# A change to a kernel

A Trainium2 kernel in raw Bass for eight cores. Each change is traced through the code before it is run; then its result is given, and at the end why.

## The inputs

From the reference program:

~~~python
kernel_name = 'mk_seq_preln_d1_jaxref_1024_7ed302'
def setup_inputs(seed: int = 0):
    np.random.seed(seed)
    _w = jnp.asarray
    def _L0_attn_setup():
        import jax, jax.numpy as jnp
        import numpy as np
        H = 16
        LN_EPS = 1e-05
        def _layernorm(x, g, b):
            mu = jnp.mean(x, axis=-1, keepdims=True)
            var = jnp.mean(jnp.square(x - mu), axis=-1, keepdims=True)
            return (x - mu) * jax.lax.rsqrt(var + LN_EPS) * g + b
        key = jax.random.key(seed)
        ks = jax.random.split(key, 4)
        B, T, D = (32, 1024, 1024)
        s = 1.0 / np.sqrt(D)
        return {'x': jax.random.normal(ks[0], (B, T, D), dtype=jnp.float32), 'ln_g': jnp.ones((D,), jnp.float32), 'ln_b': jnp.zeros((D,), jnp.float32), 'Wq': jax.random.normal(ks[1], (D, D), dtype=jnp.float32) * s, 'bq': jnp.zeros((D,), jnp.float32), 'Wk': jax.random.normal(ks[2], (D, D), dtype=jnp.float32) * s, 'bk': jnp.zeros((D,), jnp.float32), 'Wv': jax.random.normal(ks[3], (D, D), dtype=jnp.float32) * s, 'bv': jnp.zeros((D,), jnp.float32)}
    _L0_attn_in = _L0_attn_setup()
    def _L0_ffn_setup():
        import jax, jax.numpy as jnp
        import numpy as np
        DIM = 1024
        HIDDEN = 3072
        SCALE = 1.0 / 127.0
        def _dequant(w_int, dtype):
            return w_int.astype(dtype) * jnp.asarray(SCALE, dtype)
        key = jax.random.key(seed)
        k_x, k_g, k_u, k_d = jax.random.split(key, 4)
        x = jax.random.normal(k_x, (4, 2048, DIM), dtype=jnp.float32)
        w_gate = jax.random.randint(k_g, (HIDDEN, DIM), -127, 128, dtype=jnp.int32)
        w_up = jax.random.randint(k_u, (HIDDEN, DIM), -127, 128, dtype=jnp.int32)
        w_down = jax.random.randint(k_d, (DIM, HIDDEN), -127, 128, dtype=jnp.int32)
        return {'x': x, 'w_gate': w_gate, 'w_up': w_up, 'w_down': w_down}
    _L0_ffn_in = _L0_ffn_setup()
    _d = {
        "L0_attn_x": _L0_attn_in["x"],
        "L0_attn_ln_g": _L0_attn_in["ln_g"],
        "L0_attn_ln_b": _L0_attn_in["ln_b"],
        "L0_attn_Wq": _L0_attn_in["Wq"],
        "L0_attn_bq": _L0_attn_in["bq"],
        "L0_attn_Wk": _L0_attn_in["Wk"],
        "L0_attn_bk": _L0_attn_in["bk"],
        "L0_attn_Wv": _L0_attn_in["Wv"],
        "L0_attn_bv": _L0_attn_in["bv"],
        "L0_ffn_w_gate": _L0_ffn_in["w_gate"],
        "L0_ffn_w_up": _L0_ffn_in["w_up"],
        "L0_ffn_w_down": _L0_ffn_in["w_down"],
    }
    _x0 = _d["L0_attn_x"]
    _d["L0_attn_x"] = jax.random.normal(jax.random.fold_in(jax.random.key(seed), 1), (16, 2048, 1024), dtype=_x0.dtype)
    del _x0
    return _d
~~~

## The kernel

This version passes the check below. Parts that the changes do not touch are left out, as marked.

~~~python
import numpy as np
import concourse.bass as bass
import concourse.mybir as mybir
from concourse.bass_utils import run_bass_kernel_spmd
F32 = mybir.dt.float32
BF16 = mybir.dt.bfloat16
I32 = mybir.dt.int32
AF = mybir.ActivationFunctionType
AX = mybir.AxisListType
OP = mybir.AluOpType
NCORES = 8
T = 2048
D = 1024
HID = 3072
NSEQ = 2
TOK = NSEQ * T
NCH = TOK // 128
CPS = T // 128
NDT = D // 128
NHC = HID // 128
NBLK = TOK // 512
NPAIR = NHC // 2
NSB = TOK // 1024
# ... lines 24 to 30 stand in the diff
BSUM = {1: (11, 22, OP.add), 3: (12, 22, OP.subtract), 4: (21, 11, OP.subtract),
        6: (11, 12, OP.add), 7: (21, 22, OP.add)}
APLAIN = {3: 11, 4: 22}
BPLAIN = {2: 11, 5: 22}
APLACE = {1: 0, 2: 1, 5: 2, 6: 3, 7: 4, 3: 5, 4: 6}
BPLACE = {1: 0, 3: 1, 4: 2, 6: 3, 7: 4, 2: 5, 5: 6}
WBLOCK = {11: 5, 22: 6, 12: 7, 21: 8}
class Prog:
# ... lines 39 to 56 left out
    def op(self, eng, fn, *after, signal=True):
        if not signal:
            self.queue[eng].append((_flat(after), fn, None, 0))
            return None
        h, tok = self._bump(self.SIGNAL[eng], 1)
        self.queue[eng].append((_flat(after), fn, h, 1))
        return tok
    def dma(self, eng, sem, out, in_, *after):
        h, tok = self._bump("d_" + sem, 16)
        self.queue[eng].append((_flat(after), lambda e: e.dma_start(out=out, in_=in_), h, 16))
        return tok
# ... lines 68 to 85 left out
def _flat(tokens):
    out = []
    for t in tokens:
        if t is None:
            continue
        if not isinstance(t, tuple) or not isinstance(t[0], str):
            out.extend(_flat(t))
        else:
            out.append(t)
    return out
class Slots:
    def __init__(self, n):
        self.n = n
        self.free = [[] for _ in range(n)]
def build():
    nc = bass.Bass("TRN2", target_bir_lowering=False)
    def din(name, shape, dt=F32):
        return nc.dram_tensor(name, shape, dt, kind="ExternalInput").ap()
    def scratch(name, shape, dt):
        return nc.dram_tensor(name, shape, dt, kind="Internal").ap()
    x_in = din("x", [TOK, D])
    g_in = din("ln_g", [128, NDT])
    b_in = din("ln_b", [128, NDT])
    w_in = {w: din("W" + w, [NDT, 128, D]) for w in "qkv"}
    bq_in = din("bq", [128, NDT])
    bk_in = din("bk", [D])
    bv_in = din("bv", [D])
    wgu_in = din("wgu", [NPAIR, 2, 128, 4 * 512], I32)
    wd_in = din("wd", [NPAIR, 128, 4 * 512], I32)
    ident_in = din("ident", [128, 128])
    out_hbm = nc.dram_tensor("out", [TOK, D], F32, kind="ExternalOutput").ap()
    s_wgu = scratch("s_wgu", [NPAIR, 2, 128, 7 * 512], BF16)
# ... lines 118 to 124 stand in the diff
    s_m = scratch("s_m", [NSEQ, D], F32)
    arena = nc.alloc_sbuf_tensor("arena", [128, 207 * KB], mybir.dt.uint8)
    base = nc.lookup_mloc(arena).addr
    def A(name, shape, dt, kb):
        return nc.alloc_sbuf_tensor_at(name, shape, dt, offset=base + int(kb * KB)).ap()
    ident = A("ident_f", [128, 128], F32, 0)
    ones = A("ones", [128, 128], F32, 0.5)
    identb = A("ident_b", [128, 128], BF16, 1)
    st = A("st", [128, NCH, 12], F32, 1.25)
    st3 = A("st3", [128, NCH, 6], F32, 2.75)
# ... lines 135 to 144 left out
    x0 = A("x0", [128, 2, D], F32, 16.5)
    t0 = A("t0", [128, D], F32, 24.5)
    hl0 = A("hl0", [128, 2, D], BF16, 28.5)
    kst = A("kst", [128, 2, D], F32, 32.5)
    kmax = A("kmax", [128, NSEQ, D], F32, 40.5)
    ek = A("ek", [128, 2, D], F32, 32.5)
    vs = A("vs", [128, 2, D], F32, 40.5)
    esum = A("esum", [128, D], F32, 48.5)
    qc = A("qc", [128, 2, NDT, 128], F32, 24.5)
    rb = A("rb", [128, D], F32, 32.5)
    yt = A("yt", [128, D], F32, 36.5)
    ty = A("ty", [128, D], F32, 40.5)
    nb = A("nb", [128, 4, 512], F32, 44.5)
    nsum = A("nsum", [128, 2, 512], F32, 116.5)
    npr = A("npr", [128, 2, 2, 512], BF16, 120.5)
    wb = [A(f"wb{i}", [128, 9, 512], BF16, kb) for i, kb in enumerate((160.5, 169.5, 16.5))]
    wsl = [A(f"w{i}", [128, 2, NDT, D], BF16, 52.5 + 32 * i) for i in range(2)]
    stage = A("stage", [128, 2, D], F32, 116.5)
    acc = A("acc", [128, D], F32, 124.5)
    xt = A("xt", [128, 8, 2, NDT, 128], BF16, 128.5)
    x1 = A("x1", [128, 2, D], F32, 160.5)
    wkst = A("wkst", [128, NDT, D], F32, 84.5)
    t1 = A("t1", [128, D], F32, 168.5)
    hl1 = A("hl1", [128, 2, D], BF16, 172.5)
    bk_bc = A("bk_bc", [128, D], F32, 176.5)
    bv_bc = A("bv_bc", [128, D], F32, 180.5)
# ... lines 171 to 189 stand in the diff
    pbb = [pb[6 + v].bitcast(BF16) for v in range(2)]
    P = Prog(nc)
    pfree = [[] for _ in range(8)]
    turn = [0]
    def next_bank():
        i = turn[0] % 4
# ... lines 196 to 200 left out
    def group(pairs, *after, bank=None):
        i = next_bank() if bank is None else bank
        tok = None
        for n, (lhsT, rhs) in enumerate(pairs):
            last = n == len(pairs) - 1
            tok = mm(pb[i], lhsT, rhs, n == 0, last, *((list(after) + pfree[i]) if n == 0 else ()),
                     signal=last)
        return i, tok
    def dve(fn, *after):
        return P.op("vector", fn, *after)
    def act(fn, *after):
        return P.op("scalar", fn, *after)
    def pool(fn, *after):
        return P.op("gpsimd", fn, *after)
    xs = Slots(4)
    xtok = {}
    def load_x(c, i):
        xtok[c] = P.dma("sync", f"x{i}", xbuf(i), x_in[c * 128:(c + 1) * 128, :], xs.free[i])
    load_x(0, 0)
    c_id = P.dma("gpsimd", "c0", ident, ident_in[:, :])
    c_g = P.dma("scalar", "c1", g_col, g_in[:, :])
    c_b = P.dma("scalar", "c2", b_col, b_in[:, :])
# ... lines 223 to 225 left out
    def moments(src, dst, i, *after):
        a = dve(lambda e: e.bn_stats(out=bst[:, i, 0:6], in_=src[:, 0:512]), *after, bfree[i])
        b = dve(lambda e: e.bn_stats(out=bst[:, i, 6:12], in_=src[:, 512:1024]))
# ... lines 229 to 232 left out
    def stats(c, i):
# ... lines 234 to 236 left out
        v = dve(lambda e: e.tensor_scalar(out=s[:, 3:4], in0=s[:, 1:2], scalar1=1.0 + EPS,
                                          scalar2=EPS * EPS, op0=OP.mult, op1=OP.add))
        r = act(lambda e: e.activation(out=s[:, 4:6], in_=s[:, 2:4], func=AF.Sqrt), v)
        q = dve(lambda e: e.reciprocal(out=s[:, 6:8], in_=s[:, 4:6]), r)
        n = dve(lambda e: e.tensor_scalar(out=s[:, 8:10], in0=s[:, 6:8], scalar1=s[:, 0:1],
                                          scalar2=-1.0, op0=OP.mult, op1=OP.mult), q)
        o = dve(lambda e: e.tensor_scalar_add(out=s[:, 10:11], in0=s[:, 6:7], scalar1=1.0))
        return n, o
    tbuf = (t0, t1)
    hlbuf = (hl0, hl1)
    tfree = [[], []]
    hlfree = [[], []]
    def normal(src, scale, shift, j, *after):
# ... lines 250 to 257 stand in the diff
        hl = hlbuf[j]
        out = []
        for v in range(2):
            for k in range(NDT):
                tok = P.op("tensor", lambda e, v=v, k=k: e.transpose(
                    pbb[v][:, k * 128:(k + 1) * 128], hl[:, v, k * 128:(k + 1) * 128], identb),
                    *((ready, c_idb, pfree[6 + v]) if k == 0 else ()), signal=k == NDT - 1)
            flat = dst[:, v].rearrange("p a b -> p (a b)")
            if v == 0:
                m = act(lambda e, flat=flat, v=v: e.copy(flat, pbb[v]), tok, *after)
            else:
                m = dve(lambda e, flat=flat, v=v: e.tensor_copy(out=flat, in_=pbb[v]), tok, *after)
            pfree[6 + v] = [m]
            out.append(m)
        hlfree[j] = [tok]
        return out
    stg = Slots(2)
# ... lines 275 to 277 left out
    def weight_pair(w, slot, k, buf, ld):
        hi = act(lambda e: e.activation(out=wsl[slot][:, 0, k, :], in_=buf, func=AF.Copy,
                                        scale=g_col[:, k:k + 1]), ld, c_g, wfree[slot])
        lo = dve(lambda e: e.scalar_tensor_tensor(out=wsl[slot][:, 1, k, :], in0=buf,
                                                  scalar=g_col[:, k:k + 1], in1=wsl[slot][:, 0, k, :],
                                                  op0=OP.mult, op1=OP.subtract), hi)
        wtok[w].append(lo)
# ... lines 285 to 300 left out
        stg.free[i] = [wtok[w][-1]]
    wsum = {}
    wtok = {w: [] for w in "qkv"}
    def bias_row(w, dst, src, banks=(None, None)):
# ... lines 305 to 324 left out
        pfree[i] = [m]
        accfree = [tok]
        return m
    def project(w, slot, tile, h, *after, bank=None):
        hs = slice(h * 512, (h + 1) * 512)
        pairs = []
        for k in range(NDT):
            for a, b in ((0, 0), (0, 1), (1, 0)):
                pairs.append((tile[:, a, k, :], wsl[slot][:, b, k, hs]))
        return group(pairs, wtok[w][-1], *after, bank=bank)
    wbs = Slots(3)
# ... lines 336 to 339 left out
    NPIECE = 3 * NPAIR
    def piece_load(n):
        i = n % 3
        src = wgu_in[n // 2, n % 2] if n < 2 * NPAIR else wd_in[n - 2 * NPAIR]
        wbl[n] = P.dma("gpsimd", f"wb{i}", wb[i][:, 5:9, :].rearrange("p a b -> p (a b)"), src, wbs.free[i])
    def piece_sum(n):
        buf = wb[n % 3]
        sums, place = (ASUM, APLACE) if n < 2 * NPAIR else (BSUM, BPLACE)
        wbsum[n] = [dve(lambda e, m=m, a=a, b=b, op=op: e.tensor_tensor(
            out=buf[:, place[m], :], in0=buf[:, WBLOCK[a], :], in1=buf[:, WBLOCK[b], :], op=op),
            wbl[n], wbs.free[n % 3]) for m, (a, b, op) in sums.items()]
    def piece_store(n):
        i = n % 3
        if n < 2 * NPAIR:
            t = P.dma("sync", f"wbs{i}", s_wgu[n // 2, n % 2], wb[i][:, 0:7, :].rearrange("p a b -> p (a b)"),
                      wbsum[n])
            wgu_st[n] = t
        else:
            t = P.dma("sync", f"wbs{i}", s_wd[:, :, n - 2 * NPAIR, :].transpose([1, 0, 2]), wb[i][:, 0:7, :],
# ... lines 359 to 371 stand in the diff
    c_bk = None
    def prep_a(c):
        sready[c] = stats(c, c % 4)
    def prep_b(c):
        s = st[:, c, :]
        a, nready[c] = normal(xbuf(c % 4), s[:, 7:8], s[:, 9:10], c % 2, sready[c][0])
        xs.free[c % 4] = [a]
    def prep_c(c):
        i = c % 8
        xready[c] = turned(c % 2, nready[c], xt[:, i], xts.free[i])
        xstore[c] = P.dma("gpsimd", f"xst{i}", s_xT[c],
                          xt[:, i].rearrange("p v a b -> p (v a b)"), xready[c])
    def max_done(s):
        out = []
        for h in range(2):
            i = next_bank()
            for j in range(4):
                k = 4 * h + j
                tok = P.op("tensor", lambda e, i=i, j=j, k=k: e.transpose(
                    pb[i][:, j * 128:(j + 1) * 128], kmax[:, s, k * 128:(k + 1) * 128], ident),
                    *((kmtok[s], c_id, pfree[i]) if j == 0 else ()), signal=j == 3)
            m = dve(lambda e, i=i, h=h: e.tensor_reduce(
                out=mcol[:, s, 4 * h:4 * h + 4], in_=pb[i].rearrange("p (a b) -> p a b", b=128),
                axis=AX.X, op=OP.max), tok)
            pfree[i] = [m]
            out.append(m)
        i = next_bank()
        tr = P.op("tensor", lambda e, i=i: e.transpose(pb[i][0:NDT, 0:128], mcol[:, s, :], ident),
                  out, pfree[i])
        m = dve(lambda e, i=i: e.tensor_copy(out=mrow[:, s, :], in_=pb[i][0:NDT, 0:128]), tr)
        pfree[i] = [m]
        d = P.dma("sync", f"mst{s}", s_m[s].rearrange("(k p) -> k p", p=128), mrow[:, s, :], m)
# ... lines 404 to 446 left out
    for c in range(NCH):
        s, i = divmod(c, CPS)[0], c % 8
        if c + 4 < NCH:
            load_x(c + 4, c % 4)
        if 1 <= c and c + 2 < NCH:
# ... lines 452 to 454 left out
        for h in range(2):
            hs = slice(h * 512, (h + 1) * 512)
            pi, tok = early[c][h] if c in early else project("k", 0, xt[:, i], h, xready[c])
            m = dve(lambda e, pi=pi, hs=hs, c=c: e.tensor_add(
                out=kst[:, c % 2, hs], in0=pb[pi], in1=bk_bc[:, hs]), tok, c_bk, kfree[c % 2])
            pfree[pi] = [m]
            ev.append(m)
            if h == 0 and 2 <= c and c + 1 < NCH:
                prep_c(c + 1)
        xts.free[i] = [tok, xstore[c]]
# ... lines 465 to 470 left out
                out=kmax[:, s, :], in0=kmax[:, s, :], in1=kst[:, c % 2, :]), ev, kmtok[s])
        kstore[c] = P.dma("gpsimd", f"kst{c % 2}", s_k[c * 128:(c + 1) * 128, :], kst[:, c % 2, :], ev)
        kfree[c % 2] = [kstore[c], kmtok[s]]
        if 2 <= c < 2 + NDT:
            weight_tile("v", 1, c - 2)
        if c == 2 + NDT:
# ... lines 477 to 488 stand in the diff
    estok = None
# ... lines 490 to 502 stand in the diff
        a = dve(lambda e: e.tensor_sub(out=kl[:, i, :], in0=kl[:, i, :], in1=m_bc[:, s, :]),
                klk[c], mbc[s])
        b = act(lambda e: e.activation(out=ek[:, j, :], in_=kl[:, i, :], func=AF.Exp), a, ekfree[j])
        kls.free[i] = [b]
        if c % CPS == 0:
# ... lines 508 to 511 left out
    def attend(c):
        s, j = c // CPS, c % 2
        b0 = 4 + 2 * s
        for p in range(NDT):
            tok = mm(pb[b0 + p // 4][:, (p % 4) * 128:(p % 4 + 1) * 128],
                     ek[:, j, p * 128:(p + 1) * 128], vs[:, j, p * 128:(p + 1) * 128],
                     c % CPS == 0 and p % 4 == 0, c % CPS == CPS - 1,
                     *((ekready[c][0], vready[c], pfree[b0], pfree[b0 + 1]) if p == 0 else ()),
# ... lines 520 to 525 left out
    def sums_done(s):
        nonlocal esfree
        i = next_bank()
        for p in range(NDT):
            tok = mm(pb[i][:, p:p + 1], esum[:, p * 128:(p + 1) * 128], ones[:, 0:1], True, True,
                     *((estok, c_ones, pfree[i]) if p == 0 else ()), signal=p == NDT - 1)
        esfree = [tok]
        r = dve(lambda e: e.reciprocal(out=rk[:, s, :], in_=pb[i][:, 0:NDT]), tok)
        pfree[i] = [r]
        rkready[s] = r
    def attend_done(s, last):
# ... lines 537 to 539 left out
        for n in range(2):
            for q in range(2):
                ps = slice(64 * q, 64 * q + 64)
                m = dve(lambda e, n=n, q=q, ps=ps: e.tensor_tensor(
                    out=att[ps, s, 4 * n:4 * n + 4, 64 * q:64 * q + 64],
                    in0=pb[b0 + n][ps, :].rearrange("p (a b) -> p a b", b=128)[:, :, 64 * q:64 * q + 64],
                    in1=rk[ps, s, 4 * n:4 * n + 4].unsqueeze(2).to_broadcast([64, 4, 64]),
                    op=OP.mult), r, last, c_att)
# ... lines 548 to 557 stand in the diff
        wbs.free[i] = kend
    piece_load(0)
    c_bq = None
    for c in range(NCH):
        i = c % 8
        if c + 4 < NCH:
            load_xt(32 + c + 4, c + 4)
        if c + 2 < NCH:
            load_k(c + 2)
        ev = []
        for h in range(2):
            hs = slice(h * 512, (h + 1) * 512)
            pi, tok = project("v", 1, xt[:, i], h, xready[c])
            m = dve(lambda e, pi=pi, hs=hs, c=c: e.tensor_add(
                out=vs[:, c % 2, hs], in0=pb[pi], in1=bv_bc[:, hs]), tok, c_bv, vfree[c % 2])
            pfree[pi] = [m]
            ev.append(m)
            if h == 0 and c > 0:
                attend(c - 1)
            if h == 0 and (c + 1) % CPS == 0:
                sums_done(c // CPS)
            if h == 0 and c + 1 < NCH:
# ... lines 580 to 585 stand in the diff
            c_bq = bias_col("q")
        for n in range(max(c, 2 * c - 28), max(c + 1, 2 * c - 26)):
            if n + 1 < NPIECE:
                piece_load(n + 1)
            piece_sum(n)
# ... lines 591 to 593 left out
    attend(NCH - 1)
    vlast = tok
    klast3 = list(kls.free[0]) + list(kls.free[1]) + list(kls.free[2])
    vend = [vlast, vready[NCH - 1], klast3]
    qstore = {}
    hstore = {}
    qcs = Slots(2)
# ... lines 601 to 604 left out
    nbfree = []
    rbtok = {}
    yparts = {}
    yorder = [8 * b + 4 * h + j for b in range(NSB) for j in range(4) for h in range(2)]
    ystart = [attready[1], ekready[NCH - 1][1], vend, wbs.free]
    ysl = {c: n % 2 for n, c in enumerate(yorder)}
    nstore = {}
    nbtok = {}
    nsfree = [[ystart], [ystart]]
# ... lines 614 to 619 stand in the diff
        xtok[c] = P.dma("sync", f"x{i}", x0[:, i, :], x_in[c * 128:(c + 1) * 128, :], xs.free[i], extra)
        qcl[c] = P.dma("sync", f"qc{i}", qc[:, i], s_qT[:, :, c * 128:(c + 1) * 128].transpose([1, 0, 2]),
                       [qstore[(k, c // 4)] for k in range(NDT)], qcs.free[i], extra)
    def y_base(c):
        nonlocal rbfree
        i = ysl[c]
        rbtok[c] = act(lambda e: e.activation(out=rb, in_=x0[:, i, :], func=AF.Identity,
                                              bias=st[:, c, 8:9], scale=st[:, c, 10:11]),
                       xtok[c], sready[c], rbfree, ystart if c == yorder[0] else [])
        xs.free[i] = [rbtok[c]]
        yparts[c] = []
    def y_part(c, n):
# ... lines 632 to 636 left out
        for j, p in enumerate(heads):
            tok = mm(pb[b][:, j * 130:(j + 1) * 130], qc[:, i, p, :], att[:, s, p, :], j == 0, True,
                     *((qcl[c], attready[s], pfree[b]) if j == 0 else ()), signal=j == m_ - 1)
        r = rq[:, n % 2, 0:2 * m_]
        src = pb[b][:, 0:130 * m_].rearrange("p (a b) -> p a b", b=130)
        a = dve(lambda e: e.reciprocal(out=r.rearrange("p (a b) -> p a b", b=2), in_=src[:, :, 128:130]), tok)
        m = dve(lambda e: e.tensor_tensor(
            out=yt[:, 384 * n:384 * n + 128 * m_].rearrange("p (a l) -> p a l", l=64),
            in0=src[:, :, 0:128].rearrange("p a (h l) -> p a h l", l=64),
            in1=r.rearrange("p (a b) -> p a b", b=2).unsqueeze(3).to_broadcast([128, m_, 2, 64]),
            op=OP.mult), a, ytfree)
        pfree[b] = [m]
        yparts[c].append(m)
# ... lines 650 to 657 left out
    def y_var(c):
        s = st3[:, c, :]
        g = moments(rb, s, ysl[c], ytok[c])
        ytok[c] = dve(lambda e: e.tensor_scalar_add(out=s[:, 2:3], in0=s[:, 1:2], scalar1=EPS), g)
    def y_root(c):
        s = st3[:, c, :]
        hstore[c] = P.dma("sync", "hst", s_h[c * 128:(c + 1) * 128, :], rb, ytok[c])
        ytok[c] = act(lambda e: e.activation(out=s[:, 3:4], in_=s[:, 2:3], func=AF.Sqrt), ytok[c])
    def y_scale(c):
        s = st3[:, c, :]
        q = dve(lambda e: e.reciprocal(out=s[:, 4:5], in_=s[:, 3:4]), ytok[c])
        ytok[c] = dve(lambda e: e.tensor_scalar(out=s[:, 5:6], in0=s[:, 4:5], scalar1=s[:, 0:1],
                                                scalar2=-1.0, op0=OP.mult, op1=OP.mult), q)
    def y_norm(c):
# ... lines 672 to 676 left out
        rbfree = [a, hstore[c]]
    def y_turn(c):
        nonlocal tyfree
        toks = []
        for h in range(2):
            for k in range(4):
                tok = P.op("tensor", lambda e, h=h, k=k: e.transpose(
                    pb[6 + h][:, k * 128:(k + 1) * 128], ty[:, (4 * h + k) * 128:(4 * h + k + 1) * 128], ident),
                    *((ytok[c], c_id, pfree[6 + h]) if k == 0 else ()), signal=k == 3)
            toks.append(tok)
        tyfree = [tok]
        ytok[c] = toks
    def y_blocks(c):
        half = c % 8 // 4
        for h in range(2):
            m = act(lambda e, h=h: e.copy(nb[:, 2 * half + h, :], pb[6 + h]), ytok[c][h], nbfree)
            pfree[6 + h] = [m]
            nbtok[(half, h)] = m
# ... lines 695 to 712 stand in the diff
            if m in BSUM:
                x, y, op = BSUM[m]
                src = nsum[:, i, :]
                ready = dve(lambda e: e.tensor_tensor(out=src, in0=nb[:, nblock[x], :],
# ... lines 717 to 724 stand in the diff
            g = 8 * b + n
            nxt = yorder[g + 1] if g + 1 < NCH else None
            def begin(c=c, nxt=nxt):
                if nxt is not None:
                    y_fetch(nxt)
                y_part(c, 0)
            def norm(c=c, nxt=nxt):
                y_norm(c)
# ... lines 733 to 742 stand in the diff
            self.steps, self.calls, self.done, self.turn = steps, calls, 0, 0
        def __call__(self):
            self.turn += 1
            upto = min(len(self.steps), len(self.steps) * self.turn // self.calls)
            while self.done < upto:
                self.steps[self.done]()
                self.done += 1
    rfree = [[vend], [vend], [], []]
    rld = {}
    def load_ring(n):
        i = n % 4
# ... lines 754 to 770 stand in the diff
        if b == 2:
            y_fetch(yorder[0])
            y_base(yorder[0])
            fill = Steps(y_steps(0), 44)
        s0 = 4 * (b % 2)
        for k in range(NDT):
            es = slice(k * 128, (k + 1) * 128)
            pairs = []
            for d in range(NDT):
                for a, v in ((0, 0), (0, 1), (1, 0)):
                    pairs.append((wsl[0][:, a, d, es], xt[:, s0:s0 + 4, v, d, :]))
            pi, tok = group(pairs, wtok["q"][-1], [xready[4 * b + j] for j in range(4)])
            i = nq % 3
            nq += 1
            m = act(lambda e, pi=pi, i=i, k=k: e.activation(out=qs[:, i, :], in_=pb[pi], func=AF.Exp,
                                                            bias=bq_col[:, k:k + 1]), tok, c_bq, qfree[i])
            pfree[pi] = [m]
            qstore[(k, b)] = P.dma("gpsimd", f"qst{i}", s_qT[k, :, b * 512:(b + 1) * 512], qs[:, i, :], m)
            qfree[i] = [qstore[(k, b)]]
            if fill:
                fill()
        for j in range(4):
            xts.free[s0 + j] = [tok]
        if b + 2 < NBLK:
            load_q_block(b + 2)
# ... lines 796 to 801 stand in the diff
        load_nx(0, n)
    load_ring(2)
# ... lines 804 to 813 stand in the diff
        for m in SEQ:
            r = BANK[m]
            first = r not in bank
            if first:
                bank[r] = bank6[0] % 6
                bank6[0] += 1
            i = bank[r]
            pairs = pairs_of(m)
            for n, (lhsT, rhs) in enumerate(pairs):
                last = n == len(pairs) - 1
                t = mm(pb[i], lhsT, rhs, first and n == 0, last,
                       *((after_of(m), pfree[i] if first else kept[r]) if n == 0 else ()), signal=last)
            tok[m] = t
            if m == 3:
                kept[r] = act(lambda e, i=i: e.copy(s3, pb[i]), t, free)
            elif m == 2:
                kept[r] = act(lambda e, i=i: e.copy(s2, pb[i]), t, free)
                diff = pool(lambda e: e.tensor_sub(out=s3, in0=s3, in1=s2), kept["P"], kept["Q"])
            elif m == 1:
                kept[r] = act(lambda e, i=i: e.copy(s1, pb[i]), t, free)
# ... lines 834 to 839 stand in the diff
                b = dve(lambda e, j=bank["P"]: e.tensor_sub(out=s2, in0=s2, in1=pb[j]), a, tok[5], p_read)
                pfree[bank["P"]] = [p_read, b]
                pfree[i] = [q_read, a]
            elif m == 7:
# ... lines 844 to 928 stand in the diff
                              *after)
                return gtok[q]
            def gated(q, t, src):
                htok[q] = dve(lambda e: e.scalar_tensor_tensor(
                    out=hf[:, q, :], in0=src, scalar=QS, in1=gt[q], op0=OP.mult, op1=OP.mult),
                    t, gtok[q], hffree[q])
                gtfree[q] = [htok[q]]
# ... lines 936 to 990 stand in the diff
        last = []
        def write(q, t, src, j=j):
# ... lines 993 to 1019 stand in the diff
    with nc.Block() as block:
        P.emit(block)
    return nc
_NC_CACHE = {}
def kernel(**inputs):
# ... lines 1025 to 1032 left out
    def cols(v):
        return np.ascontiguousarray(v.reshape(NDT, 128).T)
    def wt(name):
        return np.ascontiguousarray(arr(name).T).reshape(NDT, 128, D)
    def blocks(w):
        w = w.reshape(2, NPAIR, 128, 2, 4, 128).transpose(0, 3, 1, 5, 4, 2)
        return np.stack([w[0, 0], w[1, 1], w[0, 1], w[1, 0]], axis=2)
    gu = np.stack([blocks(arr("L0_ffn_w_gate", np.int32)), blocks(arr("L0_ffn_w_up", np.int32))], axis=1)
    wd = arr("L0_ffn_w_down", np.int32).T.reshape(2, NPAIR, 128, 2, 512)
# ... lines 1042 to 1063 left out
~~~

## The check

Each version is built for the chip and then run in the instruction-level simulator with its race detector on. The run must end, and the outputs must be finite and agree with the reference within bounds. A version can fail by a data race, a semaphore race, a deadlock, NaN or inf, wrong values, a read of memory that it has not written, or a refusal by the build. The simulator fills memory that was never written with NaN and refuses most reads of bytes that still belong to an earlier tile.

## Change 1, to the kernel above

~~~diff
--- before.py
+++ after.py
@@ -24,7 +24,7 @@
 EPS = 1e-5
 QS = 1.0 / 127.0
 KB = 1024
-SEQ = (3, 2, 1, 5, 4, 7, 6)
+SEQ = (3, 2, 6, 1, 5, 4, 7)
 BANK = {3: "P", 2: "Q", 1: "R", 5: "P", 4: "Q", 7: "R", 6: "T"}
 ASUM = {1: (11, 22, OP.add), 2: (21, 22, OP.add), 5: (11, 12, OP.add),
         6: (21, 11, OP.subtract), 7: (12, 22, OP.subtract)}
@@ -118,7 +118,7 @@
     s_wd = scratch("s_wd", [7, 128, NPAIR, 512], BF16)
     s_xT = scratch("s_xT", [NCH, 128, 2 * D], BF16)
     s_n = scratch("s_n", [NSB, 7, 4, 128, D], BF16)
-    s_g = scratch("s_g", [NCH // 2, 7, 128, NPAIR, 256], BF16)
+    s_g = scratch("s_g", [NCH // 2, 4, 128, NPAIR, 128], F32)
     s_k = scratch("s_k", [TOK, D], F32)
     s_qT = scratch("s_qT", [NDT, 128, TOK], F32)
     s_h = scratch("s_h", [TOK, D], F32)
@@ -171,19 +171,20 @@
     m_bc = A("m_bc", [128, NSEQ, D], F32, 184.5)
     kl = A("kl", [128, 3, D], F32, 192.5)
     qs = A("qs", [128, 3, 512], F32, 192.5)
-    nx = [A(f"nx{i}", [128, 4, 2, 4, 128], BF16, 160.5 + 8 * i if i < 4 else 84.5 + 8 * (i - 4))
-          for i in range(7)]
+    nx = [A(f"nx{i}", [128, 4, 2, 4, 128], BF16, kb) for i, kb in
+          enumerate((160.5, 168.5, 176.5, 184.5, 84.5, 92.5, 100.5, 66.5, 74.5, 128.5))]
     ring = [A(f"ring{i}", [128, 7, 4, 128], BF16, kb) for i, kb in enumerate((108.5, 198.5, 52.5, 59.5))]
-    hf = A("hf", [128, 9, 512], F32, 66.5)
-    ho = A("ho", [128, 7, 4, 2, 128], BF16, 128.5)
-    ps = A("ps", [128, 2, 3, 512], F32, 142.5)
-    gt = [A(f"gt{i}", [128, 512], F32, kb) for i, kb in enumerate((124.5, 126.5, 154.5, 156.5))]
+    hf = A("hf", [128, 4, 512], F32, 136.5)
+    ps = A("ps", [128, 2, 3, 512], F32, 144.5)
+    gt = [A(f"gt{i}", [128, 512], F32, kb) for i, kb in enumerate((124.5, 126.5, 156.5, 158.5))]
+    hb = A("hb", [128, 4, NPAIR, 128], F32, 16.5)
+    hsum = [A(f"hsum{i}", [128, NPAIR, 128], F32, kb) for i, kb in enumerate((192.5, 198.5))]
+    hring = [A(f"hr{i}", [128, NPAIR, 2, 128], BF16, kb)
+             for i, kb in enumerate((8, 116.5, 128.5, 74.5, 160.5, 108.5, 66.5))]
     wdn = [A(f"wdn{i}", [128, NPAIR, 512], BF16, kb)
-           for i, kb in enumerate((16.5, 28.5, 40.5, 160.5, 172.5, 84.5, 96.5))]
-    hring = [A(f"hr{i}", [128, NPAIR, 2, 128], BF16, kb)
-             for i, kb in enumerate((108.5, 198.5, 116.5, 52.5, 58.5, 64.5, 70.5))]
-    h1 = [A(f"h1{i}", [128, 2, D], F32, kb) for i, kb in enumerate((184.5, 76.5))]
-    ost = A("ost", [128, 4, 512], F32, 128.5)
+           for i, kb in enumerate((40.5, 168.5, 180.5, 84.5, 96.5, 52.5, 136.5))]
+    h1 = [A(f"h1{i}", [128, D], F32, kb) for i, kb in enumerate((80.5, 124.5))]
+    ost = [A(f"ost{i}", [128, 512], F32, kb) for i, kb in enumerate((134.5, 166.5, 156.5, 158.5))]
     def xbuf(i):
         return x0[:, i, :] if i < 2 else x1[:, i - 2, :]
     pb = [nc.alloc_psum_tensor(f"pb{i}", [128, 512], F32).ap() for i in range(8)]
@@ -250,8 +251,8 @@
         t, hl = tbuf[j], hlbuf[j]
         a = act(lambda e: e.activation(out=t, in_=src, func=AF.Identity, bias=shift, scale=scale),
                 *after, tfree[j])
-        b = dve(lambda e: e.tensor_copy(out=hl[:, 0], in_=t), a, hlfree[j])
-        d = dve(lambda e: e.tensor_sub(out=hl[:, 1], in0=t, in1=hl[:, 0]), b)
+        b = act(lambda e: e.copy(hl[:, 0], t), a, hlfree[j])
+        d = dve(lambda e: e.tensor_sub(out=hl[:, 1], in0=t, in1=hl[:, 0]), b, hlfree[j])
         tfree[j] = [d]
         return a, d
     def turned(j, ready, dst, *after):
@@ -359,13 +360,22 @@
                       wbsum[n])
             wd_st[n - 2 * NPAIR] = t
         wbs.free[i] = [t]
-    sready = {}
-    nready = {}
     xts = Slots(8)
     xstore = {}
     xready = {}
+    kls = Slots(3)
+    klk = {}
+    kstore = {}
+    def load_k(c):
+        i = c % 3
+        klk[c] = P.dma("sync", f"kl{i}", kl[:, i, :], s_k[c * 128:(c + 1) * 128, :], kstore[c], kls.free[i])
+    def load_xt(n, c):
+        i = n % 8
+        xready[c] = [P.dma("sync", f"xl{i}", xt[:, i].rearrange("p v a b -> p (v a b)"), s_xT[c],
+                           xstore[c], xts.free[i])]
+    sready = {}
+    nready = {}
     kfree = [[], []]
-    kstore = {}
     mready = {}
     mbc = {}
     kmtok = {}
@@ -477,12 +487,12 @@
             c_bv = bias_row("v", bv_bc, bv_in)
         if c == CPS + 1:
             max_done(0)
+        if c >= NCH - 4:
+            load_xt(32 + c - NCH + 4, c - NCH + 4)
+    load_k(0)
+    load_k(1)
     max_done(1)
     wfree[0] = [klast]
-    kls = Slots(3)
-    for i in range(3):
-        kls.free[i] = []
-    klk = {}
     ekfree = [[kstore[NCH - 2], kstore[NCH - 1]], [kstore[NCH - 2], kstore[NCH - 1]]]
     vfree = [[mready[0], mready[1]], [mready[0], mready[1]]]
     esfree = []
@@ -490,13 +500,6 @@
     ekready = {}
     vready = {}
     attready = {}
-    def load_k(c):
-        i = c % 3
-        klk[c] = P.dma("sync", f"kl{i}", kl[:, i, :], s_k[c * 128:(c + 1) * 128, :], kstore[c], kls.free[i])
-    def load_xt(n, c):
-        i = n % 8
-        xready[c] = [P.dma("sync", f"xl{i}", xt[:, i].rearrange("p v a b -> p (v a b)"), s_xT[c],
-                           xstore[c], xts.free[i])]
     def exps(c):
         nonlocal estok, esfree
         s, i, j = c // CPS, c % 3, c % 2
@@ -548,10 +551,6 @@
                 out.append(m)
             pfree[b0 + n] = [out[-2], out[-1]]
         attready[s] = out
-    for c in range(4):
-        load_xt(32 + c, c)
-    for c in range(2):
-        load_k(c)
     exps(0)
     kend = [klast, kfree[0], kfree[1], tfree, hlfree, ev, xs.free]
     for i in range(3):
@@ -580,6 +579,8 @@
                 exps(c + 1)
         vready[c] = ev
         xts.free[i] = [tok]
+        if c >= NCH - 4:
+            load_xt(64 + c - NCH + 4, c - NCH + 4)
         if 1 <= c <= NDT:
             weight_tile("q", 0, c - 1)
         if c == NDT + 1:
@@ -614,6 +615,7 @@
     npfree = [[ystart], [ystart]]
     nmade = {}
     nlow = {}
+    nhigh = {}
     def y_fetch(c):
         i = ysl[c]
         extra = ystart if c in yorder[:2] else []
@@ -695,18 +697,22 @@
     nblock = {11: 0, 21: 1, 12: 2, 22: 3}
     def y_product(b, j, n):
         nonlocal nbfree
-        if n > 1:
-            k = n - 2
+        if n > 2:
+            k = n - 3
             nstore[(b, k, j)] = P.dma("sync", f"npr{k % 2}", s_n[b, k, j],
                                       npr[:, k % 2].rearrange("p v t -> p (v t)"), nlow[k])
             npfree[k % 2] = [nstore[(b, k, j)]]
+        if 1 < n < 9:
+            k = n - 2
+            whole, ready = nmade[k]
+            nlow[k] = dve(lambda e: e.tensor_sub(out=npr[:, k % 2, 1, :], in0=whole, in1=npr[:, k % 2, 0, :]),
+                          nhigh[k], ready, npfree[k % 2])
+            nsfree[k % 2] = [nlow[k], nhigh[k]]
+            nbfree = [nlow[k], nhigh[k]]
         if 0 < n < 8:
             k = n - 1
-            whole, hi, ready = nmade[k]
-            nlow[k] = dve(lambda e: e.tensor_sub(out=npr[:, k % 2, 1, :], in0=whole, in1=npr[:, k % 2, 0, :]),
-                          hi, ready, npfree[k % 2])
-            nsfree[k % 2] = [nlow[k], hi]
-            nbfree = [nlow[k], hi]
+            part, made = nmade[k]
+            nhigh[k] = act(lambda e: e.copy(npr[:, k % 2, 0, :], part), made, npfree[k % 2])
         if n < 7:
             m, i = SEQ[n], n % 2
             ready = list(nbtok.values())
@@ -717,8 +723,7 @@
                                                       in1=nb[:, nblock[y], :], op=op), ready, nsfree[i])
             else:
                 src = nb[:, nblock[BPLAIN[m]], :]
-            hi = act(lambda e: e.copy(npr[:, i, 0, :], src), ready, npfree[i])
-            nmade[n] = (src, hi, ready)
+            nmade[n] = (src, ready)
     def y_steps(b):
         out = []
         for n, c in enumerate(yorder[8 * b:8 * b + 8]):
@@ -733,10 +738,10 @@
                 if nxt is not None:
                     y_base(nxt)
             out += [begin, lambda c=c: y_part(c, 1), lambda c=c: y_part(c, 2), lambda c=c: y_sum(c),
-                    lambda c=c: y_var(c), lambda c=c: y_root(c), lambda c=c: y_scale(c), norm,
+                    lambda: None, lambda c=c: y_var(c), lambda c=c: y_root(c), lambda c=c: y_scale(c), norm,
                     lambda c=c: y_turn(c), lambda c=c: y_blocks(c)]
             if n % 2 == 1:
-                out += [lambda j=n // 2, m=m: y_product(b, j, m) for m in range(9)]
+                out += [lambda j=n // 2, m=m: y_product(b, j, m) for m in range(10)]
         return out
     class Steps:
         def __init__(self, steps, calls):
@@ -754,17 +759,17 @@
         k = n % (2 * NPAIR)
         rld[n] = P.dma("sync", f"ring{i}", ring[i].rearrange("p m a b -> p (m a b)"), s_wgu[k // 2, k % 2],
                        wgu_st[k], rfree[i])
-    nxfree = [[vend, wbs.free] for _ in range(7)]
+    nxfree = [[vend, wbs.free] for _ in range(7)] + [[], [], []]
     nxld = {}
     def load_nx(b, n):
-        nxld[(b, n)] = P.dma("sync", f"nx{n}", nx[n].rearrange("p j v a t -> p j (v a t)"),
-                             s_n[b, n].transpose([1, 0, 2]), [nstore[(b, n, j)] for j in range(4)], nxfree[n])
+        i = (7 * b + n) % 10
+        nxld[(b, n)] = P.dma("sync", f"nx{i}", nx[i].rearrange("p j v a t -> p j (v a t)"),
+                             s_n[b, n].transpose([1, 0, 2]), [nstore[(b, n, j)] for j in range(4)], nxfree[i])
     qfree = [[klast3] for _ in range(3)]
     nq = 0
     def load_q_block(b):
         for j in range(4):
             load_xt(64 + 4 * b + j, 4 * b + j)
-    load_q_block(0)
     load_q_block(1)
     fill = None
     for b in range(NBLK):
@@ -796,6 +801,8 @@
     qlast = tok
     rfree[2] = [qlast]
     rfree[3] = [qlast]
+    for i in range(7, 10):
+        nxfree[i] = [qlast]
     load_ring(0)
     load_ring(1)
     for n in range(7):
@@ -804,10 +811,7 @@
     load_ring(3)
     bank6 = [0]
     psfree = [[qlast, qfree], [qlast, qfree]]
-    nset = [0]
-    def strassen(pairs_of, after_of, use12, use21, use11, use22, step):
-        k = nset[0] % 2
-        nset[0] += 1
+    def strassen(k, pairs_of, after_of, use12, use21, use11, use22, step):
         s3, s2, s1 = ps[:, k, 0, :], ps[:, k, 1, :], ps[:, k, 2, :]
         free = psfree[k]
         bank, tok, kept = {}, {}, {}
@@ -834,6 +838,9 @@
                 both = pool(lambda e: e.tensor_add(out=s1, in0=s1, in1=s3), kept["R"], diff)
             elif m == 5:
                 p_read = use12(i, t)
+                c = dve(lambda e, i=bank["T"]: e.tensor_add(out=s1, in0=pb[i], in1=s1), tok[6], both)
+                pfree[bank["T"]] = [c]
+                u22 = use22(s1, c)
             elif m == 4:
                 a = dve(lambda e, i=i: e.tensor_add(out=s2, in0=pb[i], in1=s3), t, diff)
                 q_read = use21(i, [t, a])
@@ -844,85 +851,81 @@
                 c = dve(lambda e, i=i: e.tensor_add(out=s2, in0=pb[i], in1=s2), t, b)
                 pfree[i] = [c]
                 u11 = use11(s2, c)
-            else:
-                c = dve(lambda e, i=i: e.tensor_add(out=s1, in0=pb[i], in1=s1), t, both)
-                pfree[i] = [c]
-                u22 = use22(s1, c)
             step(m, t)
         psfree[k] = [u11, u22, a, both]
     hblock = {11: 0, 12: 1, 21: 2, 22: 3}
-    def hidden_sums(b, p, htok):
-        made, low = {}, {}
-        reads = {q: [] for q in range(4)}
-        def total(k):
-            m = SEQ[k]
-            if m in ASUM:
-                x, y, op = ASUM[m]
-                x, y = hblock[x], hblock[y]
-                q = 4 + list(ASUM).index(m)
-                ready = pool(lambda e: e.tensor_tensor(out=hf[:, q, :], in0=hf[:, x, :], in1=hf[:, y, :],
-                                                       op=op), htok[x], htok[y], hffree[q])
-                reads[x].append(ready)
-                reads[y].append(ready)
-            else:
-                q = hblock[APLAIN[m]]
-                ready = htok[q]
-            made[k] = (q, hf[:, q, :].rearrange("p (j t) -> p j t", t=128), ready)
-        def high(k):
-            q, src, ready = made[k]
-            low[k] = act(lambda e: e.copy(ho[:, k, :, 0, :], src), ready, hofree[k])
-        def rest(k):
-            q, src, ready = made[k]
-            lo = dve(lambda e: e.tensor_sub(out=ho[:, k, :, 1, :], in0=src, in1=ho[:, k, :, 0, :]),
-                     low[k], ready, hofree[k])
-            low[k] = lo
-            if q >= 4:
-                hffree[q] = [lo]
-            else:
-                reads[q].append(lo)
-                hffree[q] = reads[q]
-        def store(k):
-            gstore[(b, p, k)] = P.dma("sync", f"ho{k}", s_g[4 * b:4 * b + 4, k, :, p, :].transpose([1, 0, 2]),
-                                      ho[:, k].rearrange("p j v t -> p j (v t)"), low[k])
-            hofree[k] = [gstore[(b, p, k)]]
-        def step(i):
-            for k, f in ((i - 3, store), (i - 2, rest), (i - 1, high), (i, total)):
-                if 0 <= k < 7:
-                    f(k)
-            if i == 9:
-                for q in range(4):
-                    hffree[q] = reads[q]
-        return [lambda: None] + [lambda i=i: step(i) for i in range(10)]
     pending = []
-    hffree = [[] for _ in range(9)]
-    hofree = [[] for _ in range(7)]
+    hffree = [[] for _ in range(4)]
     gtfree = [[qfree], [qfree], [qfree], [qfree]]
     gstore = {}
     lastmm = [None]
+    def store_hidden(b, p, q, tok):
+        gstore[(b, q)] = P.dma("sync", f"hf{q}", s_g[4 * b:4 * b + 4, q, :, p, :].transpose([1, 0, 2]),
+                               hf[:, q, :].rearrange("p (j t) -> p j t", t=128), tok)
+        hffree[q] = [gstore[(b, q)]]
     wdl = {}
-    hld = {}
+    hbl = {}
+    hbfree = [[] for _ in range(4)]
+    hsfree = [[], []]
     hrfree = [[] for _ in range(7)]
+    hready = {}
+    hmade = {}
+    NHS = 7 * (NCH // 2)
+    hlast = {11: 4, 21: 2, 12: 6, 22: 6}
     def load_down(n, *after):
         wdl[n] = P.dma("sync", f"wdn{n}", wdn[n].rearrange("p a b -> p (a b)"),
                        s_wd[BPLACE[SEQ[n]]].rearrange("p a b -> p (a b)"), list(wd_st.values()), *after)
-    def load_hr(n):
+    def load_hb(j, x):
+        q = hblock[x]
+        hbl[(j, x)] = P.dma("sync", f"hb{q}", hb[:, q].rearrange("p a t -> p (a t)"),
+                            s_g[j, q].rearrange("p a t -> p (a t)"), gstore[(j // 4, q)], hbfree[q])
+    def hidden_total(n):
         j, k = divmod(n, 7)
-        hld[n] = P.dma("sync", f"hr{n % 7}", hring[n % 7].rearrange("p a v t -> p (a v t)"),
-                       s_g[j, k].rearrange("p a b -> p (a b)"),
-                       [gstore[(j // 4, p, k)] for p in range(NPAIR)], hrfree[n % 7])
+        m = SEQ[k]
+        if m in ASUM:
+            x, y, op = ASUM[m]
+            src = hsum[n % 2]
+            ready = dve(lambda e: e.tensor_tensor(out=src, in0=hb[:, hblock[x]], in1=hb[:, hblock[y]], op=op),
+                        hbl[(j, x)], hbl[(j, y)], hsfree[n % 2])
+            used = (x, y)
+        else:
+            x = APLAIN[m]
+            src = hb[:, hblock[x]]
+            ready = hbl[(j, x)]
+            used = (x,)
+        hi = act(lambda e: e.copy(hring[n % 7][:, :, 0, :], src), ready, hrfree[n % 7])
+        hmade[n] = (src, ready, hi, used)
+    def hidden_rest(n):
+        j, k = divmod(n, 7)
+        src, ready, hi, used = hmade[n]
+        lo = dve(lambda e: e.tensor_sub(out=hring[n % 7][:, :, 1, :], in0=src, in1=hring[n % 7][:, :, 0, :]),
+                 hi, ready, hrfree[n % 7])
+        hready[n] = lo
+        if SEQ[k] in ASUM:
+            hsfree[n % 2] = [lo]
+        for x in hblock:
+            if x in used:
+                hbfree[hblock[x]] = [lo, ready, hi]
+            if hlast[x] == k and j + 1 < NCH // 2:
+                load_hb(j + 1, x)
     for b in range(NSB):
         fill = Steps(y_steps(b + 1), 150) if b + 1 < NSB else None
         if b == NSB - 1:
             yend = [nsfree, npfree, nbfree, tyfree, ytfree, rbfree, qcs.free, xs.free]
-            for n in range(3):
-                load_down(n, yend)
-            hrfree[2] = yend
+            for q in range(4):
+                hbfree[q] = yend
+            for i, x in ((0, 8), (1, None), (2, 9), (3, 8), (4, 0)):
+                hrfree[i] = [yend, [] if x is None else nxfree[x]]
+            hsfree[0] = [qfree]
+            for x in hblock:
+                load_hb(0, x)
+            load_down(0, yend)
         for p in range(NPAIR):
             n = (b * NPAIR + p) * 2
             gtok = {}
             htok = {}
             def operands(n):
-                return lambda m: [(ring[n % 4][:, APLACE[m], k, :], nx[SEQ.index(m)][:, :, v, k, :])
+                return lambda m, b=b: [(ring[n % 4][:, APLACE[m], k, :], nx[(7 * b + SEQ.index(m)) % 10][:, :, v, k, :])
                                   for k in range(4) for v in range(2)]
             def silu(q, t, src, *after):
                 gtok[q] = act(lambda e: e.activation(out=gt[q], in_=src, func=AF.Silu, scale=QS), t, gtfree[q],
@@ -936,55 +939,53 @@
                 return htok[q]
             def step(m, t):
                 lastmm[0] = t
-                if pending:
+                while pending and m != 7:
                     pending.pop(0)()
                 if fill:
                     fill()
+                k = SEQ.index(m)
                 if p == NPAIR - 1 and step.u == 1:
-                    nxfree[SEQ.index(m)] = [t]
-                    if b + 1 < NSB:
-                        load_nx(b + 1, SEQ.index(m))
+                    nxfree[(7 * b + k) % 10] = [t]
+                    if 3 <= k + 3 < 7 and b + 1 < NSB:
+                        load_nx(b + 1, k + 3)
+                    if b == NSB - 1 and k in (1, 2, 4, 5):
+                        load_down({1: 1, 2: 2, 4: 3, 5: 4}[k], nxfree[(7 * b + k - 1) % 10],
+                                  nxfree[(7 * b + k) % 10])
+                if p == NPAIR - 2 and step.u == 1 and k < 3 and b + 1 < NSB:
+                    load_nx(b + 1, k)
+                if b == NSB - 1 and step.u == 1 and p >= NPAIR - 5 and k in (2, 5):
+                    n = p - (NPAIR - 5)
+                    (hidden_total if k == 2 else hidden_rest)(n)
             for u, use in enumerate((silu, gated)):
                 step.u = u
-                strassen(operands(n + u), lambda m, n=n + u: (rld[n], nxld[(b, SEQ.index(m))]),
+                strassen(u, operands(n + u), lambda m, n=n + u: (rld[n], nxld[(b, SEQ.index(m))]),
                          lambda i, t: use(2, t, pb[i]), lambda i, t: use(1, t, pb[i]),
                          lambda src, t: use(0, t, src), lambda src, t: use(3, t, src), step)
                 rfree[(n + u) % 4] = [lastmm[0]]
                 if n + u + 4 < 2 * NPAIR * NSB:
                     load_ring(n + u + 4)
-            pending.extend(hidden_sums(b, p, htok))
+            for q in (2, 3, 1, 0):
+                pending.append(lambda b=b, p=p, q=q, tok=htok[q]: store_hidden(b, p, q, tok))
     while pending:
         pending.pop(0)()
-    hend = [lastmm[0], hffree, hofree, gtfree, psfree]
-    hrfree[0] = [rfree[0]]
-    hrfree[1] = [rfree[1]]
-    for i in range(3, 7):
-        hrfree[i] = hend
-    h1s = Slots(2)
-    h1s.free = [hend, hend]
+    hend = [lastmm[0], hffree, gtfree, psfree]
+    hrfree[5] = [rfree[0]]
+    hsfree[1] = [rfree[1]]
+    hrfree[6] = [nxfree[7]]
+    h1free = [[hend, nxfree[8]], [hend]]
     h1ld = {}
-    ofree = [hend, hend, hend, hend]
+    ofree = [hend, [hend, nxfree[0]], hend, hend]
     outs = []
     def load_h1(j):
-        i = j % 2
         for h in range(2):
             c = 8 * (j // 4) + 4 * h + j % 4
-            h1ld[(j, h)] = P.dma("sync", f"h1{i}{h}", h1[i][:, h, :], s_h[c * 128:(c + 1) * 128, :],
-                                 hstore[c], h1s.free[i])
-    for n in range(3):
-        load_hr(n)
-    load_down(3, hend)
-    load_hr(3)
-    load_down(4, hend)
-    load_hr(4)
+            h1ld[(j, h)] = P.dma("sync", f"h1{h}", h1[h], s_h[c * 128:(c + 1) * 128, :], hstore[c], h1free[h])
     load_down(5, hend)
-    load_hr(5)
     load_down(6, hend)
-    load_hr(6)
     load_h1(0)
-    load_h1(1)
+    hidden_total(5)
     def store_out(q, c, ws, m):
-        o = P.dma("sync", f"out{q}", out_hbm[c * 128:(c + 1) * 128, ws], ost[:, q, :], m)
+        o = P.dma("sync", f"out{q}", out_hbm[c * 128:(c + 1) * 128, ws], ost[q], m)
         ofree[q] = [o]
         outs.append(o)
     for j in range(NCH // 2):
@@ -993,27 +994,29 @@
             h, w = q // 2, q % 2
             c = 8 * (j // 4) + 4 * h + j % 4
             ws = slice(w * 512, (w + 1) * 512)
-            m = dve(lambda e: e.scalar_tensor_tensor(out=ost[:, q, :], in0=src, scalar=QS,
-                                                     in1=h1[j % 2][:, h, ws], op0=OP.mult, op1=OP.add),
-                    t, h1ld[(j, h)], ofree[q])
+            m = dve(lambda e: e.scalar_tensor_tensor(out=ost[q], in0=src, scalar=QS, in1=h1[h][:, ws],
+                                                     op0=OP.mult, op1=OP.add), t, h1ld[(j, h)], ofree[q])
             pending.append(lambda: store_out(q, c, ws, m))
             last.append(m)
             return m
         def step(m, t, j=j):
             n = 7 * j + SEQ.index(m)
             hrfree[n % 7] = [t]
-            if n + 7 < 7 * (NCH // 2):
-                load_hr(n + 7)
-            while pending and m in (3, 7, 6):
+            while pending and m in (3, 4):
                 pending.pop(0)()
-        strassen(lambda m, j=j: [(hring[SEQ.index(m)][:, p, v, :], wdn[SEQ.index(m)][:, p, :])
-                                 for p in range(NPAIR) for v in range(2)],
-                 lambda m, j=j: (hld[7 * j + SEQ.index(m)], wdl[SEQ.index(m)]),
+            if n + 6 < NHS:
+                hidden_total(n + 6)
+            if n + 5 < NHS:
+                hidden_rest(n + 5)
+        strassen(1, lambda m, j=j: [(hring[SEQ.index(m)][:, p, v, :], wdn[SEQ.index(m)][:, p, :])
+                                    for p in range(NPAIR) for v in range(2)],
+                 lambda m, j=j: (hready[7 * j + SEQ.index(m)], wdl[SEQ.index(m)]),
                  lambda i, t: write(1, t, pb[i]), lambda i, t: write(2, t, pb[i]),
                  lambda src, t: write(0, t, src), lambda src, t: write(3, t, src), step)
-        h1s.free[j % 2] = last
-        if j + 2 < NCH // 2:
-            load_h1(j + 2)
+        for h in range(2):
+            h1free[h] = last
+        if j + 1 < NCH // 2:
+            load_h1(j + 1)
     while pending:
         pending.pop(0)()
     P.op("sync", lambda e: e.nop(), outs, signal=False)
~~~

### Trace

1. The diff, in order.
- `SEQ` becomes (3, 2, 6, 1, 5, 4, 7), so bank T opens third.
- `s_g` becomes [16, 4, 128, 12, 128] F32.
- Layout: ten `nx` slots, four `hf` blocks, `ps` and `gt` moved, new `hb` and `hsum`, and `hring`, `wdn`, `h1`, `ost` moved.
- `normal`: the high half moves to the scalar engine.
- `load_k` and `load_xt` are defined and issued earlier.
- `y_product` gains a stage, now 10 trips. `y_steps` gains an empty step.
- `load_nx` uses slot `(7 * b + n) % 10`.
- `strassen` takes `k`; product 6 is consumed at m == 5.
- `hidden_sums` is replaced by `store_hidden`, `load_hb`, `hidden_total`, `hidden_rest`.
- The step functions, the prologue of the down phase and the output stores are rewritten.

2. SEQ and `strassen`. P, Q, T, R open at positions 0 to 3. P holds M3+M5, Q holds M2+M4, R holds M1+M7. At m == 5, `c` adds bank T to s1 and waits `tok[6], both`. `both` was emitted at m == 1, position 3, before position 4, so s1 = M1+M3-M2, and adding M6 gives block 22. At m == 4 and m == 7, s2 becomes M4+M3, then M4-M5, then plus M1+M7, which is block 11. T's bank is released by `pfree[bank["T"]] = [c]`. On bank P, `b` waits `p_read`; on Q, `use21` waits `a`. The algebra and the two-reader ordering hold.

3. `normal`. `b` on the scalar engine waits `a` and `hlfree[j]`; `d` waits `b`. `tfree` = [d] comes after `b`, so both readers of `t` are finished. Closed.

4. Early loads. In the k loop at c = 28, `load_xt(32, 0)` fills slot 0, whose last user was c = 24, under `xts.free[0]`. At c = 31 it fills slot 3, used by 27. `prep_c(29)` writes slot 5 in trip 28, so there is no overlap. In the v loop the same arithmetic replaces `load_q_block(0)`. `load_k(0)` waits `kstore[0]`, and no printed tensor occupies 192.5 to 204.5 in the k phase. Closed as far as the printed lines go.

5. `y_product`. For product k, the total comes at n = k, high at k+1, rest at k+2, store at k+3. At call n the store of n-3 sets `npfree` before high of n-1 reads it (same parity), and rest of n-2 sets `nsfree` before total of n. Last store: k = 6 at n = 9, inside `range(10)`. Closed.

6. `nx` slots. b = 0 uses 0..6, b = 1 uses 7, 8, 9, 0..3, b = 2 uses 4..9 and 0, b = 3 uses 1..7. Is `nstore` present when `load_nx(b+1, 0)` is called at p = 10, u = 1? `y_steps` has 8·11 + 4·10 = 128 steps. That call is turn 148, so 128·148//150 = 126 steps are done, including y_product 7 of the last group; k = 0 was stored at trip 3. Later loads come at turn 149 and beyond. Products 3..6 go to the slots that products 0..3 have just freed at p = 11. Slots 7..9 start with `nxfree[i] = [qlast]`. Closed.

7. `store_hidden`. The source view and `s_g[4b:4b+4, q, :, p, :]` transposed are both [128, 4, 128] F32. `gstore[(b, q)]` keeps only the last pair's token, but each gated write waits `hffree[q]`, the previous store, so the last token implies all twelve. Closed.

8. Reuse of `hb`. Readers by position: k0 uses 11; k1 21, 22; k2 21, 11; k3 11, 22; k4 11, 12; k5 22; k6 12, 22. `hlast` = {11: 4, 21: 2, 12: 6, 22: 6} agrees. `hbfree` holds the last vector and scalar tokens. The Trainium skill's PSUM page states that those queues are strict FIFO, so the last token covers earlier readers. `hb` at 16.5 to 40.5 covers x0, qc, rb, yt, all released through `yend`.

9. Memory under the hidden sums during the last block. Each `hsum` is 12·128·4 = 6144 bytes: hsum0 at 192.5 to 198.5, hsum1 at 198.5 to 204.5. Each `ring` is 7·4·128·2 = 7168 bytes: ring1 at 198.5 to 205.5. So hsum1 lies wholly inside ring1. Is hsum1 written only after ring1 is finished?

The guard is `hsfree[1] = [rfree[1]]`, placed after the main loop. Before that, `hsfree = [[], []]`, and at the start of b = 3 only `hsfree[0] = [qfree]` is set.

Early totals run from `if b == NSB - 1 and step.u == 1 and p >= NPAIR - 5 and k in (2, 5)`, with n = p - 7.
- p = 7: n = 0, product 3 is in APLAIN, so no hsum is used.
- p = 8: n = 1, SEQ[1] = 2 is in ASUM, `src = hsum[n % 2]` = hsum1. The vector instruction waits `hbl[(0, 21)]`, `hbl[(0, 22)]` and `hsfree[1]`, which is empty.
- p = 10: n = 3, product 1 is in ASUM, hsum1 again.

10. What is in ring1 at that point? At p = 8, u = 1 the piece is (3·12 + 8)·2 + 1 = 89, and 89 % 4 = 1. The stationary operands of the running `strassen` call are `ring[1][:, APLACE[m], k, :]`. The total is emitted at k == 2, after product 6; products 1, 5, 4 and 7 still have to read ring1.

11. Could an indirect wait order them? The total waits only on the two `hb` loads, issued at the start of b = 3, and earlier vector work. No ring1 matmul token of this call precedes it on the vector queue through a printed wait: `c` at m == 5, waiting `tok[6]`, comes later. `fill` is None at b = 3, so no y work sits there either. Products 3, 2 and 6 may therefore be reading ring1 while it is written. Product 1 is not made to wait on this vector write either; it waits its loads and bank R's older release. The reads of products 3, 2, 6 and 1 and the write are unordered, on every schedule of the wait graph. Where the write lands first, APLACE blocks 0 to 5 of ring1 (6144 of 7168 bytes) hold F32 sums read as BF16 weights, so values would suffer too. At p = 10 the piece is 93, also ring1, and it repeats.

12. Remaining overlaps. hr2 (128.5) is guarded by nx9, hr3 (74.5) by nx8, hr4 (160.5) by nx0; b = 3 does not use those slots. wdn1 (168.5 to 180.5) waits slots 1 and 2, wdn2 waits 2 and 3, wdn3 waits 4 and 5, wdn4 waits 5 and 6, matching the addresses. hr5 waits ring0, hr6 waits nx7, wdn5 and wdn6 wait `hend`. Ring trips: at step n, total n+6 writes slot (n-1) % 7, freed at step n-1. These hold.

13. Waits name only tokens already emitted, so a cycle is not expected. The one fault is the missing ring1 guard on the early hsum1 writes at p = 8 and 10 of the last block. It is certain in the wait graph, and the race precedes any wrong value in the output. The forecast is a data race in SBUF between the vector write of hsum1 and the matmul reads of ring1.

Verdict before the run: it fails with a data race (chance of passing: 3 in 100).

### Result

The version failed with a data race.

~~~text
RaceCondition: Single-core race (core 0)
READ(npr_72) without proper synchronization with prior op WRITE(npr_72) which is Activation instruction #224, but this READ is only synchronized with Activation instructions through #223.
Prior Instruction I-9100 : ACT TensorCopy out=[dt.bfloat16@npr_72_set+1024:[[2048, 128], [1, 512]]] in=[dt.float32@nb_70_set:[[2048, 128], [1, 512]]]  update:S[ac]++1
Current Instruction I-4905 : DVE TensorTensor out=[dt.bfloat16@npr_72_set+1536:[[2048, 128], [1, 512]]] in=[dt.float32@nsum_71_set:[[1024, 128], [1, 512]], dt.bfloat16@npr_72_set+1024:[[2048, 128], [1, 512]]] op=AluOpType.subtract  update:S[dv]++1
~~~

## Trying a fix

The message pairs I-9100, the scalar copy of `nb` block 0 (product 2, `n` = 1) into `npr` half 1 at +1024, with I-4905, a subtract whose `in0` is `nsum` half 0 (product 3, `n` = 0) but whose `npr` operands are half 1 (+1024, +1536). In `y_product` at n = 2, the lambda for `nlow[0]` is queued while `k` is 0; then the change's new `k = n - 1` rebinds it to 1, and the queued lambda runs later with that value. Its wait, `nhigh[0]`, covers the other half. The lambda must bind its own `k`. The trace missed this. The ring1 race of its steps 9 to 11 remains behind it; each early rest precedes the next early total, so `hsum[0]` alone can serve totals 0 to 4.

~~~diff
--- before.py
+++ after.py
@@ -706,5 +706,5 @@
             k = n - 2
             whole, ready = nmade[k]
-            nlow[k] = dve(lambda e: e.tensor_sub(out=npr[:, k % 2, 1, :], in0=whole, in1=npr[:, k % 2, 0, :]),
+            nlow[k] = dve(lambda e, k=k: e.tensor_sub(out=npr[:, k % 2, 1, :], in0=whole, in1=npr[:, k % 2, 0, :]),
                           nhigh[k], ready, npfree[k % 2])
             nsfree[k % 2] = [nlow[k], nhigh[k]]
@@ -885,7 +885,7 @@
         if m in ASUM:
             x, y, op = ASUM[m]
-            src = hsum[n % 2]
+            src = hsum[n % 2 if n > 4 else 0]
             ready = dve(lambda e: e.tensor_tensor(out=src, in0=hb[:, hblock[x]], in1=hb[:, hblock[y]], op=op),
-                        hbl[(j, x)], hbl[(j, y)], hsfree[n % 2])
+                        hbl[(j, x)], hbl[(j, y)], hsfree[n % 2 if n > 4 else 0])
             used = (x, y)
         else:
@@ -903,5 +903,5 @@
         hready[n] = lo
         if SEQ[k] in ASUM:
-            hsfree[n % 2] = [lo]
+            hsfree[n % 2 if n > 4 else 0] = [lo]
         for x in hblock:
             if x in used:
~~~

With `k` bound, the subtract for product `k` reads and writes the half that `nhigh[k]` filled, as its waits and store assume. Totals 1 to 4 use only `hsum[0]`, guarded first by `qfree` and then by the previous `lo`; total 6 follows the same chain, and `hsum[1]` is first written at total 9, under `rfree[1]`. No space or semaphore is added. The remaining risk is a further overlap hidden in lines left out, which the printed addresses make unlikely. Chance of passing: 84 in 100.

The patched version passed the check.

The pass confirms that the `k=k` binding cures the reported race. The `hsum` edits were not run alone, so that overlap is shown by the code, not a run, and the version was not run on a chip. The cause's "the change's new `k = n - 1`" is false: that line stood before; new is that it follows the lambda.

## Why change 1 failed

The rule is Python's: a queued lambda looks up a free name when the instruction is emitted, as in `P.op`, while `P.dma` receives operands already evaluated. Before the change `k = n - 1` was the last binding, made in the subtraction's own block. A chip is harmed too: for n = 2 to 7 the instruction names the wrong `npr` slot, and product 3's low half is stored without being computed.

The trace in hindsight. The outcome was forecast rightly but from another cause: the trace blamed `hsum1` over `ring1`. Step 5 is false: "rest at k+2" and "Closed." take the subtraction made at n = k + 2 to use product k's slot, where for n = 2 to 7 it uses slot (n - 1) % 2. Step 13 is false in "The one fault is the missing ring1 guard".

The overlap in steps 9 to 11 does follow from the code. `hsfree[1]` is empty at piece 89, and at piece 93 it holds only the subtraction of `hidden_rest(1)`, which waits for no matmul of piece 93. No run showed it, since the check stopped earlier. The patched version does not have it: the early totals keep to `hsum[0]`. Step 4 rested partly on left-out lines.

To carry over. When stages are reordered inside a function that queues lambdas, list each free name in each lambda and find the last assignment to it that runs before the instruction is emitted, in the scope that owns the name. Evaluate the operand with that value, not the one in force where the lambda is written.
